# A change to a kernel

A Trainium2 kernel in raw Bass. Each change is traced through the code before it is run; then its result is given, and at the end why.

## The inputs

From the reference program:

~~~python
kernel_name = 'mk_vit_tower_d2_tok_img256_r4_e4b103'
~~~

The reference program's inputs, by name, type and shape:

~~~text
x: float32 [4, 3, 224, 224]
L0_tok_ln1_g: float32 [192]
L0_tok_ln1_b: float32 [192]
L0_tok_W1: float32 [192, 64]
L0_tok_b1: float32 [64]
L0_tok_ln2_g: float32 [64]
L0_tok_ln2_b: float32 [64]
L0_tok_Wp1: float32 [64, 64]
L0_tok_bp1: float32 [64]
L0_tok_lnp_g: float32 [64]
L0_tok_lnp_b: float32 [64]
L0_tok_Wp2: float32 [64, 64]
L0_tok_bp2: float32 [64]
L0_attn_wq: float32 [64, 64]
L0_attn_wk: float32 [64, 64]
L0_attn_wv: float32 [64, 64]
L0_attn_wa: float32 [64, 128]
L0_attn_wg: float32 [64, 64]
L0_attn_wo: float32 [64, 64]
L0_attn_gn_weight: float32 [64]
L0_attn_gn_bias: float32 [64]
L0_attn_bias: float32 [64]
L0_ffn_sW1: float32 [64, 64]
L0_ffn_sb1: float32 [64]
L0_ffn_sW2: float32 [64, 128]
L0_ffn_sb2: float32 [128]
L0_ffn_sW3: float32 [128, 64]
L0_ffn_sb3: float32 [64]
L0_ffn_eW1: float32 [4, 64, 128]
L0_ffn_eb1: float32 [4, 128]
L0_ffn_eW2: float32 [4, 128, 64]
L0_ffn_eb2: float32 [4, 64]
L0_ffn_eW3: float32 [4, 64, 64]
L0_ffn_eb3: float32 [4, 64]
L0_ffn_gW: float32 [64, 4]
L0_ffn_gb: float32 [4]
L1_attn_Q: float32 [8, 32, 64]
L1_attn_K: float32 [8, 32, 64]
L1_attn_VO: float32 [8, 64, 64]
L1_ffn_router_w: float32 [8, 64]
L1_ffn_w1: float32 [8, 64, 64]
L1_ffn_b1: float32 [8, 64]
L1_ffn_w2: float32 [8, 64, 64]
L1_ffn_b2: float32 [8, 64]
~~~

## The kernel

This version passes the check below. Parts that the changes do not touch are left out, as marked.

~~~python
from contextlib import ExitStack
import numpy as np
import concourse.bass as bass
from concourse import mybir
from concourse.alu_op_type import AluOpType as ALU
F32 = mybir.dt.float32
F32R = mybir.dt.float32r
ACT = mybir.ActivationFunctionType
AX = mybir.AxisListType
B, C, IMG, PS = 4, 3, 224, 8
NP = IMG // PS
TOK = NP * NP
HALF = TOK // 2
HCOL = NP // 2
D = 64
FEAT = C * PS * PS
KF = FEAT // 2
REP = 3
EPS = 1e-5
T = 112
NT = TOK // T
HEADS, R = 8, 32
HG = 4
NH = B * HEADS
TURN = 1
LEAD = 15
E0, E1 = 4, 8
PAIRS = E1 // 2
GT = 98
NGT = HALF // GT
NQ = 2 * NGT
HROWS = 98
OJ, OC = 2, HCOL // 2
GROUPS = 7
class Tally:
    def __init__(self, start=0):
        self.n, self.reg = start, 0
    def one(self):
        self.n += 1
        return 1
    def now(self):
        return self.reg + self.n
    def next(self):
        return self.reg + self.n + 1
def repeat(engine, start, stop, per, body):
    before = {t: t.n for t in per}
    with engine.Fori(start, stop) as i:
        for t, k in per.items():
            t.reg = (i - start) * k if start else i * k
        body(i)
        for t, k in per.items():
            assert t.n - before[t] == k, (t.n - before[t], k)
    for t, k in per.items():
        t.n, t.reg = before[t] + k * (stop - start), 0
TABLE_A = [("ident", 128), ("w1_t", FEAT), ("c64", D), ("ln1_g", 2), ("ln1_b", 2), ("b1", 1),
# ... lines 56 to 63 left out
TABLE_B = [("ident", 128), ("center", 128), ("mean", 128), ("router", R), ("mw1", PAIRS * 128),
           ("mw2", PAIRS * D), ("mb2", 128), ("sel1", E1 * 128), ("idx1", E1), ("mb1", PAIRS)]
def columns(table):
    at, out = 0, {}
    for name, n in table:
        out[name] = (at, at + n)
        at += n
    return out, at
COLS_A, WIDTH_A = columns(TABLE_A)
EARLY_A = COLS_A["wp1_t"][0]
COLS_B, WIDTH_B = columns(TABLE_B)
def build(nc, x, table_a, table_b, out):
    ctx = ExitStack()
    with ctx:
        def sem(name):
            return ctx.enter_context(nc.semaphore(name))
        def sb(stack, name, shape, dt=F32):
            return stack.enter_context(nc.sbuf_tensor(name, shape, dt))
        wb = sb(ctx, "wb", [128, WIDTH_B])
        H = sb(ctx, "H", [128, B, HALF])
# ... lines 84 to 87 left out
        VB = sb(ctx, "VB", [128, HEADS, 2 * D + 2])
        XV = sb(ctx, "XV", [T, B, NT, D])
        mx = sb(ctx, "mx", [T, 2, 2, NT])
        mxf = sb(ctx, "mxf", [T, NT])
        mhl = sb(ctx, "mhl", [T, 2 * NT], F32R)
        mT = sb(ctx, "mT", [2 * NT, T], F32R)
        reg1 = ExitStack()
        state = sb(reg1, "state", [128, B, HALF])
# ... lines 96 to 107 left out
        X = sb(patches, "X", [T, C, PS, IMG])
# ... lines 109 to 114 left out
        patches.close()
        xs0 = sb(reg1, "xs0", [128, B, TOK], F32R)
        ew1r = sb(reg1, "ew1r", [128, 2, E0, 128], F32R)
        h1 = sb(reg1, "h1", [128, E0, 2, HALF])
# ... lines 119 to 125 left out
        QKH = sb(reg1, "QKH", [128, 2, B * 2, TOK], F32R)
        QKL = sb(reg1, "QKL", [128, 2, B * 2, TOK], F32R)
        reg2 = ExitStack()
        wa = sb(reg2, "wa", [128, WIDTH_A])
        XF = sb(reg2, "XF", [D, B, TOK])
        sq = sb(reg2, "sq", [128, B, HALF])
        rs = sb(reg2, "rs", [128, HALF])
        reg2.close()
        reg2 = ExitStack()
        XVs = sb(reg2, "XVs", [T, 4, NT * D])
        VBs = sb(reg2, "VBs", [128, 4, 2 * D + 2])
        PT = sb(reg2, "PT", [T, 2, TOK])
        CT = sb(reg2, "CT", [128, HALF])
        zi = sb(reg2, "zi", [GT, NQ])
        part = sb(reg2, "part", [GT, 3, NQ * D])
        acc = sb(reg2, "acc", [GT, 2, NQ * D])
        OUT = sb(reg2, "OUT", [GT, 2 * B, NQ * D])
        sb(reg2, "past_norm", [128, 160])
        Qs = sb(reg2, "Qs", [HROWS, 4, TOK], F32R)
        Ks = sb(reg2, "Ks", [HROWS, 4, TOK], F32R)
        reg2.close()
        reg1.close()
        reg1 = ExitStack()
        sqm = sb(reg1, "sqm", [128, B, HALF])
        rsm = sb(reg1, "rsm", [128, HALF])
        wT1 = sb(reg1, "wT1", [96, B, HALF], F32R)
        mb2r = sb(reg1, "mb2r", [96, 2, 128], F32R)
        sel1r = sb(reg1, "sel1r", [96, PAIRS, 2, 128], F32R)
        gate1 = Gate(lambda n, shape, dt=F32: sb(reg1, n, shape, dt), E1)
        HX = sb(reg1, "HX", [128, B, HALF])
        g1 = sb(reg1, "g1", [128, B, PAIRS, 2, HALF])
        Y = sb(reg1, "Y", [128, B, HALF])
        OT = sb(reg1, "OT", [OJ * NP, B, 2, OC * D])
        reg1.close()
        row_store = [nc.dram_tensor(f"row_store{n}", (2, TOK), F32, kind="Internal").ap() for n in range(4)]
        P = ctx.enter_context(nc.psum_tensor("P", [128, 8, 512], F32))
        def bank(n, w=HALF):
            return P[:, n, 0:w]
        def A(name, rows=128):
            lo, hi = COLS_A[name]
            return wa[0:rows, lo:hi]
        def Bt(name, rows=128):
            lo, hi = COLS_B[name]
            return wb[0:rows, lo:hi]
        def col(name, n=0, rows=128):
            lo = COLS_A[name][0] + n
            return wa[0:rows, lo:lo + 1]
        def square_buf(S):
            return sqm if S == 5 else sq
        def rstd_buf(S):
            return rsm if S == 5 else rs
        TOK2, POOL3, GATE, MOE0, ATT, MOE1 = range(6)
        pixels_in, wa_in, wb_in = sem("pixels_in"), sem("wa_in"), sem("wb_in")
        xf_in = [sem(f"xf_in{b}") for b in range(B)]
        vec_step, act_step = sem("vec_step"), sem("act_step")
        split0, high_done, w0_split = sem("split0"), sem("high_done"), sem("w0_split")
        pair_full, pair_done, turned_full, turned_done = sem("pair_full"), sem("pair_done"), sem("turned_full"), sem("turned_done")
        gate_full, gate_used, base_ready = sem("gate_full"), sem("gate_used"), sem("base_ready")
        out_full, out_done = sem("out_full"), sem("out_done")
        w1_full, w1_ready, wp1_full, wp1_ready = sem("w1_full"), sem("w1_ready"), sem("wp1_full"), sem("wp1_ready")
        eps_set, woy_ready, sel0_ready, sel1_ready = sem("eps_set"), sem("woy_ready"), sem("sel0_ready"), sem("sel1_ready")
        stats_ready, sd_ready, xn_ready = sem("stats_ready"), sem("sd_ready"), sem("xn_ready")
        turned, xT_ready, patch_full, t0_done = sem("turned"), sem("xT_ready"), sem("patch_full"), sem("t0_done")
        vo_full, vb_ready = sem("vo_full"), sem("vb_ready")
        means_set, copied, rstd_full = sem("means_set"), sem("copied"), sem("rstd_full")
        centred, squared, var_full, rstd_ready, normed = (sem("centred"), sem("squared"), sem("var_full"),
                                                          sem("rstd_ready"), sem("normed"))
        main_full, silu_ready, h0_ready = sem("main_full"), sem("silu_ready"), sem("h0_ready")
        h_ready = sem("h_ready")
        rows_cleared = sem("rows_cleared")
        logits_out, logits_turned = sem("logits_out"), sem("logits_turned")
        logits_full, expo_in, expo_out, gates_ready = (sem("logits_full"), sem("expo_in"), sem("expo_out"),
                                                       sem("gates_ready"))
        hid_full, hid_done = sem("hid_full"), sem("hid_done")
        wbc_full, wbc_done, moe_full = sem("wbc_full"), sem("wbc_done"), sem("moe_full")
        qk_full, qk_hi, qk_lo = sem("qk_full"), sem("qk_hi"), sem("qk_lo")
        qk_raw, pool_hi, qk_split = sem("qk_raw"), sem("pool_hi"), sem("qk_split")
        xv_full, xv_done, ones_set = sem("xv_full"), sem("xv_done"), sem("ones_set")
        slot_in = [sem(f"slot_in{s}") for s in range(4)]
        value_in = [sem(f"value_in{s}") for s in range(4)]
        mrow_in = [sem(f"mrow_in{s}") for s in range(4)]
        rows_out = sem("rows_out")
        max_full, max_done, mhl_ready = sem("max_full"), sem("max_done"), sem("mhl_ready")
        turn_full, turn_done = sem("turn_full"), sem("turn_done")
        st_full, exp_done, av_done, ctx_done = sem("st_full"), sem("exp_done"), sem("av_done"), sem("ctx_done")
        proj_full, proj_done, block_done = sem("proj_full"), sem("proj_done"), sem("block_done")
        sums, grouped, summed, join_full = sem("sums"), sem("grouped"), sem("summed"), sem("join_full")
        stored = [sem(f"stored{b}") for b in range(B)]
        block = ctx.enter_context(nc.Block())
        LEAD_BANKS = (0, 1, 6)
        QK_ORDER = ((0, 0), (1, 0), (0, 1), (1, 1))
        FIRST_RING = ((4, 5), (6, 7))
        LATER_RING = ((2, 3), (4, 5))
        XV_BANK = 7
        BETWEEN = {0: ("qk", 2, 0), 1: ("qk", 2, 1), 2: ("qk", 2, 2), 3: ("qk", 2, 3), 4: ("xv", 1), 5: ("qk", 3, 0),
                   6: ("qk", 3, 1), 7: ("qk", 3, 2), 9: ("qk", 3, 3), 10: ("xv", 2), 11: ("xv", 3)}
        MOE1_BANKS = (7, 6)
        GATE_PAIRS = (4, 2)
        TANH_AT = 6
        OUT_PARTS = ((0, 4), (4, OC))
        def hid_index():
            index, n = {}, 0
            for b in range(B + 1):
                if b >= 1:
                    for p in range(E0 // 2):
                        for h in range(2):
                            index["l2", b - 1, p, h] = n
                            n += 1
                    for h in range(2):
                        index["s2", b - 1, h] = n
                        n += 1
                    index["wT", b - 1] = n
                    n += 1
# ... lines 239 to 246 left out
        HID = hid_index()
        WBC_BANKS = (5, 6)
        def hidden_pair(m):
            return 2 * (m % 2) if m < 3 * PAIRS else 0
        def wait_centred(engine, S, b):
            if S == TOK2:
                engine.wait_ge(t0_done, GROUPS)
            elif S == POOL3:
                engine.wait_ge(main_full, b + 1)
            else:
                engine.wait_ge(centred, 4 * (S - GATE) + b + 1)
        def bias_of(S):
            return biasc[:, S - POOL3:S - POOL3 + 1] if S in (POOL3, GATE, MOE0) else None
        def rows_bank(S, b):
            return bank(4 + b if S == MOE0 else b)
        def var_bank(S):
            return {TOK2: 3, MOE0: 0}.get(S, 4)
        def rstd_bank(S, b):
            return bank(4 + b if S == TOK2 else b) if S != MOE0 else rows_bank(S, b)
        def main_bank(S, b):
            return bank((4 if S == GATE else 0) + (b + 1) % B)
        LN, EXP, SILU = "natural_log", "exp_and_others", "silu_and_others"
        @block.sync
        def _(sync):
            for b in range(B):
                sync.dma_start(X[NP * b:NP * (b + 1), :, :, :].rearrange("i c p w -> i c (p w)"),
                               x[b].rearrange("c (i p) w -> i c (p w)", p=PS)).then_inc(pixels_in, 16)
            sync.wait_ge(pixels_in, 16 * B)
            sync.dma_start(wa[:, EARLY_A:WIDTH_A], table_a[:, EARLY_A:WIDTH_A]).then_inc(wb_in, 16)
            sync.dma_start(wb[:, :], table_b).then_inc(wb_in, 16)
            def features_in(b):
                sync.wait_ge(normed, 4 * ATT + b + 1)
                for h in range(2):
                    sync.dma_start(XF[:, b, h * HALF:(h + 1) * HALF],
                                   xhat[h * D:(h + 1) * D, b, :]).then_inc(xf_in[b], 16)
            def fill_stacks(i, s):
                rows = slice(s * R, (s + 1) * R)
                for dst, src in ((Qs[0:R, s, :], QKH[rows, 0, i, :]), (Qs[R:2 * R, s, :], QKH[rows, 0, i, :]),
                                 (Qs[2 * R:3 * R, s, :], QKL[rows, 0, i, :]),
                                 (Ks[0:R, s, :], QKH[rows, 1, i, :]), (Ks[R:2 * R, s, :], QKL[rows, 1, i, :]),
                                 (Ks[2 * R:3 * R, s, :], QKH[rows, 1, i, :])):
                    sync.dma_start(dst.bitcast(F32), src.bitcast(F32)).then_inc(slot_in[s], 16)
            def fill_values(b, group, s):
                sync.dma_start(XVs[:, s, :], XV[:, b, :, :].rearrange("p t d -> p (t d)")).then_inc(value_in[s], 16)
                sync.dma_start(VBs[:, s, :], VB[:, group * 4 + s, :]).then_inc(value_in[s], 16)
            def rows_to_store(i, s):
                sync.wait_ge(turn_done, 4 * i + s + 1)
                sync.dma_start(row_store[s].rearrange("r (t c) -> (r t) c", c=T), mT[:, :].bitcast(F32)).then_inc(rows_out, 16)
            def rows_to_stack(i, s):
                sync.wait_ge(rows_out, 16 * (4 * i + s) + 16)
                sync.dma_start(Qs[96:98, s, :].bitcast(F32), row_store[s]).then_inc(mrow_in[s], 16)
            features_in(0)
            sync.wait_ge(qk_lo, 4)
            fill_stacks(0, 0)
            features_in(1)
            fill_stacks(0, 1)
            features_in(2)
            features_in(3)
            for s in range(2, 4):
                fill_stacks(0, s)
            sync.wait_ge(qk_lo, 8)
            sync.wait_ge(xv_done, B)
            for s in range(4):
                fill_values(0, 0, s)
            for s in range(2):
                rows_to_store(0, s)
                rows_to_stack(0, s)
            def heads(i, b, group):
                for s in range(4):
                    on = (i + (s >= 2), (s + 2) % 4)
                    rows_to_store(*on)
                    sync.wait_ge(st_full, 7 * (4 * i + s) + 7)
                    fill_stacks(i + 1, s)
                    rows_to_stack(*on)
                    sync.wait_ge(proj_full, 4 * i + s + 1)
                    fill_values(b, group, s)
            def image(b):
                heads(2 * b, b, 1)
                sync.wait_ge(qk_split, 8 * (B - 1))
                heads(2 * b + 1, b + 1, 0)
            repeat(sync, 0, B - 1, {}, image)
            heads(2 * B - 2, B - 1, 1)
            for s in range(2, 4):
                rows_to_store(2 * B - 1, s)
                rows_to_stack(2 * B - 1, s)
            rows = out.rearrange("b (k i h j cd) d -> b i k h j (cd d)", k=REP, i=NP, h=2, j=OJ)
            for b in range(B):
                sync.wait_ge(out_done, 2 * b + 2)
                for j in range(OJ):
                    for k in range(REP):
                        sync.dma_start(rows[b, :, k, :, j, :], OT[j * NP:(j + 1) * NP, b, :, :]).then_inc(stored[b], 16)
            for b in range(B):
                sync.wait_ge(stored[b], 16 * REP * OJ)
        @block.scalar
        def _(scalar):
            scalar.dma_start(wa[:, 0:EARLY_A], table_a[:, 0:EARLY_A]).then_inc(wa_in, 16)
            steps = Tally()
            def deviations(g, p):
                scalar.wait_ge(stats_ready, g + 1)
                nc.scalar.activation(sd[:, p, :], mv[:, p, :, 1], ACT.Sqrt, bias=eps[0:T, :]).then_inc(sd_ready, 1)
            def turned_patches(g, p):
                scalar.wait_ge(turned, g + 1)
                for k in range(2):
                    nc.scalar.activation(xT[:, p, k, :], P[0:KF, 2 * p + k, 0:4 * T], ACT.Identity,
                                         bias=col("ln1_b", k, KF), scale=col("ln1_g", k, KF)).then_inc(xT_ready, 1)
            def tokens_out(g, p):
                scalar.wait_ge(patch_full, g + 1)
                nc.scalar.activation(
                    state.rearrange("p b (j i) -> p b j i", i=NP)[:, :, bass.ds(2 * g, 2), :].rearrange("p b j i -> p j b i"),
                    P[:, 4 + p, 0:2 * T].rearrange("p (j b i) -> p j b i", j=2, b=B), ACT.Identity,
                    bias=b1c[:, :]).then_inc(t0_done, 1)
            scalar.wait_ge(eps_set, 1)
            scalar.wait_ge(wa_in, 16)
            scalar.wait_ge(w1_ready, 1)
            deviations(0, 0)
            deviations(1, 1)
            turned_patches(0, 0)
            def cycle(g, p):
                deviations(g + 1, 1 - p)
                turned_patches(g, p)
                tokens_out(g - 1, 1 - p)
            def two(i):
                cycle(2 * i + 1, 1)
                cycle(2 * i + 2, 0)
# ... lines 371 to 375 left out
            def norm(S):
                nc.scalar.preload_act_table_set(LN)
                for b in range(B):
                    wait_centred(scalar, S, b)
                    nc.scalar.activation(square_buf(S)[:, b, :], state[:, b, :] if S == TOK2 else rows_bank(S, b), ACT.Square,
                                         **({} if bias_of(S) is None else dict(bias=bias_of(S)))).then_inc(squared, 1)
                scalar.wait_ge(var_full, S + 1)
                nc.scalar.activation(rstd_buf(S)[:, :], bank(var_bank(S)), ACT.Ln, bias=eps[:, :]).then_inc(act_step, steps.one())
                nc.scalar.preload_act_table_set(EXP)
                scalar.wait_ge(act_step, steps.now())
                nc.scalar.activation(rstd_buf(S)[:, :], rstd_buf(S)[:, :], ACT.Exp, scale=-0.5).then_inc(rstd_ready, 1)
# ... lines 387 to 404 left out
            def exponents(gate, n):
                src, dst = (gate.dif, gate.ex) if n == 0 else (gate.d21, gate.e21)
                nc.scalar.activation(dst, src, ACT.Exp).then_inc(expo_out, 1)
            def hidden(key, dst, func, bias=None, rows=128, width=HALF):
                k = HID[key]
                scalar.wait_ge(hid_full, k + 1)
                nc.scalar.activation(dst, P[0:rows, k % 4, 0:width], func, **({} if bias is None else dict(bias=bias)))\
                  .then_inc(hid_done, 1)
# ... lines 413 to 437 left out
            def project_high(n):
                q, g = QK_ORDER[n]
                for h in range(2):
                    scalar.wait_ge(qk_full, 2 * n + h + 1)
                    nc.scalar.activation(QKH[:, q, g, h * HALF:(h + 1) * HALF], bank(FIRST_RING[n % 2][h]), ACT.Copy)\
                      .then_inc(qk_hi, 1)
            def project_raw(b, n):
                q, g = QK_ORDER[n]
                m = 4 * (b - 1) + n
                for h in range(2):
                    scalar.wait_ge(qk_full, 8 * b + 2 * n + h + 1)
                    nc.scalar.activation(QKL[:, q, 2 * b + g, h * HALF:(h + 1) * HALF].bitcast(F32),
                                         bank(LATER_RING[m % 2][h]), ACT.Copy).then_inc(qk_raw, 1)
            def values_out(b):
                scalar.wait_ge(xv_full, b + 1)
                nc.scalar.activation(XV[:, b, :, 0:D - 1],
                                     P[0:T, XV_BANK, 0:NT * D].rearrange("p (t d) -> p t d", d=D)[:, :, 0:D - 1],
                                     ACT.Copy).then_inc(xv_done, 1)
            for n in range(4):
                project_high(n)
            for n in range(4):
                project_raw(1, n)
            values_out(0)
            for kind, *at in BETWEEN.values():
                if kind == "qk":
                    project_raw(*at)
                else:
                    values_out(*at)
            def exp_tile(k, p, first):
                scalar.wait_ge(st_full, k + 1)
                if not first:
                    scalar.wait_ge(av_done, k - 1)
                nc.scalar.activation(PT[:, p, :].rearrange("p (c n) -> p c n", c=2), P[0:T, 2 + 2 * p:4 + 2 * p, 0:HALF],
                                     ACT.Exp, scale=float(D) ** -0.5).then_inc(exp_done, 1)
            def context_out(n, first):
                scalar.wait_ge(av_done, 7 * n + 7)
                if not first:
                    scalar.wait_ge(proj_full, n)
                nc.scalar.activation(CT[:, :], bank(6), ACT.Copy).then_inc(ctx_done, 1)
            def four_heads(i, first=False):
                for s in range(4):
                    for u in range(NT):
                        n, step = 4 * i + s, 7 * s + u
                        exp_tile(7 * n + u, step % 2, first and step < 2)
                        if u == 0 and not (first and s == 0):
                            context_out(n - 1, first and s == 1)
                        if u == 6 and s == 0 and not first:
                            group_out(i - 1)
            def group_out(i):
                scalar.wait_ge(sums, 3 * i + 3)
                nc.scalar.activation(OUT[:, i, :], acc[:, 0, :], ACT.Copy).then_inc(grouped, 1)
# ... lines 489 to 493 left out
            def gelu(m):
                scalar.wait_ge(pair_full, m + 1)
                n = hidden_pair(m)
                nc.scalar.activation(g1[:, m // PAIRS, m % PAIRS, :, :], P[:, n:n + 2, 0:HALF], ACT.Gelu,
                                     bias=Bt("mb1")[:, m % PAIRS:m % PAIRS + 1]).then_inc(pair_done, 1)
            for m in range(TANH_AT):
                gelu(m)
# ... lines 501 to 504 left out
            def rows_out_of(b, part):
                c0, c1 = OUT_PARTS[part]
                scalar.wait_ge(out_full, 2 * b + part + 1)
                nc.scalar.activation(OT[:, b, :, :].rearrange("p h (c d) -> p h c d", d=D)[:, :, c0:c1, :],
                                     P[0:OJ * NP, part, 0:(c1 - c0) * 128].rearrange("p (c h d) -> p h c d", h=2, d=D),
                                     ACT.Copy).then_inc(out_done, 1)
# ... lines 511 to 525 left out
            def heads(i, first=False, final=False):
                for s, (dst, a, b_) in enumerate(((acc[:, 0, :], part[:, 0, :], part[:, 1, :]),
                                                  (acc[:, 1, :], acc[:, 0, :], part[:, 2, :]),
                                                  (acc[:, 0, :], acc[:, 1, :], part[:, 0, :]))[0:2 if final else 3], 1):
                    pool.wait_ge(proj_done, 4 * i + s + 1)
                    if s > 1:
                        pool.wait_ge(sums, 3 * i + s - 1)
                    elif not first:
                        pool.wait_ge(grouped, i)
                    nc.gpsimd.tensor_tensor(dst, a, b_, ALU.add).then_inc(sums, 1)
# ... lines 536 to 544 left out
        def _(pe):
            def mm(dst, lhsT, rhs, start=True, stop=True, **more):
                return nc.tensor.matmul(dst, lhsT, rhs, start=start, stop=stop, **more)
# ... lines 548 to 554 left out
            def turn(g, p):
                pe.wait_ge(xn_ready, g + 1)
                for q in range(4):
                    for k in range(2):
                        last = nc.tensor.transpose(P[0:KF, 2 * p + k, q * T:(q + 1) * T], xn[:, p, q, k * KF:(k + 1) * KF],
                                                   A("ident", T)[:, 0:T])
                last.then_inc(turned, 1)
            def project(g, p):
                pe.wait_ge(xT_ready, 2 * g + 2)
                for k in range(2):
                    for h in range(2):
                        last = mm(P[h * D:(h + 1) * D, 4 + p, 0:2 * T], w1c[:, k, :], xT[:, p, k, 2 * T * h:2 * T * (h + 1)],
                                  k == 0, k == 1)
                last.then_inc(patch_full, 1)
            turn(0, 0)
            pe.wait_ge(w1_ready, 1)
            def two(i):
                turn(2 * i + 1, 1)
                project(2 * i, 0)
                turn(2 * i + 2, 0)
                project(2 * i + 1, 1)
            repeat(pe, 0, 3, {}, two)
            project(6, 0)
            def norm(S, source=None, count=None, meanwhile=None):
                if source is not None:
                    for b in range(B):
                        pe.wait_ge(source, count(b))
                        mm(bank(b), Bt("center"), H[:, b, :]).then_inc(centred, 1)
                for b in range(B):
                    pe.wait_ge(squared, B * S + b + 1)
# ... lines 585 to 598 left out
            last.then_inc(vo_full, 1)
            mm(P[:, 1, 0:128], A("wp1_t"), Bt("center"))
            mm(P[:, 2, 0:128], A("wp2_t"), Bt("center"))
            mm(P[:, 2, 128:256], A("wo_t"), Bt("center"))
            for n, name in enumerate(("bp1", "bp2", "abias")):
                last = mm(P[:, 1, 128 + n:129 + n], Bt("center"), col(name))
            last.then_inc(wp1_full, 1)
            pe.wait_ge(means_set, 1)
# ... lines 607 to 617 left out
            def token_rows(b):
                if b == B - 1:
                    pe.wait_ge(act_step, GATE + 1)
                mm(main_bank(GATE, b), A("wp2"), act[:, b, :]).then_inc(main_full, 1)
# ... lines 622 to 626 left out
            for b in range(B):
                mm(bank(4 + b), Bt("center"), H[:, b, :], True, False)
            for b in range(B):
                pe.wait_ge(silu_ready, B + b + 1)
                mm(bank(4 + b), woyc[:, :], state[:, b, :], False, True).then_inc(centred, 1)
            def gated_rows(b):
                if b == B - 1:
                    pe.wait_ge(act_step, MOE0 + 1)
                mm(main_bank(MOE0, b), woy[:, :], state[:, b, :]).then_inc(main_full, 1)
            norm(MOE0, meanwhile=gated_rows)
            def logits(weights, S):
                for b in range(B):
                    pe.wait_ge(normed, 4 * S + b + 1)
                    last = mm(P[b * R:(b + 1) * R, 4, 0:HALF], weights, xhat[:, b, :])
                last.then_inc(logits_full, 1)
            def turn_logits(gate, n):
                pe.wait_ge(logits_out, n)
                for ct in range(NGT):
                    last = nc.tensor.transpose(P[0:GT, 4, ct * 128:(ct + 1) * 128], gate.lt[:, ct * GT:(ct + 1) * GT], Bt("ident"))
                last.then_inc(logits_turned, 1)
            def bank_of(key, first):
                k = HID[key]
                n, size = k % 4, 4
                if k - size >= first:
                    pe.wait_ge(hid_done, k - size + 1)
                elif k < size:
                    pe.wait_ge(h_ready, B)
                return n
            def gate_rows(n, wsp, b, full):
                for ct in range(NGT):
                    last = nc.tensor.transpose(P[0:96, n, ct * GT:(ct + 1) * GT], wsp[:, ct * B + b, :].bitcast(F32),
                                               Bt("ident", GT)[:, 0:GT])
                last.then_inc(full, 1)
            ew2 = A("ew2").rearrange("p (e n) -> p e n", e=E0)
            ew3 = A("ew3").rearrange("p (e n) -> p e n", e=E0 // 2)
            sw2 = A("sw2").rearrange("p (h n) -> p h n", h=2)
            def first_layer(b):
                mm(bank(bank_of(("s1", b), 0)), A("sw1"), xhat[:, b, :]).then_inc(hid_full, 1)
                pe.wait_ge(split0, 2 * b + 2)
                if b == 0:
                    pe.wait_ge(w0_split, 1)
                for e in range(E0):
                    for h in range(2):
                        n = bank_of(("l1", b, e, h), 0)
                        for part in range(2):
                            last = mm(bank(n), ew1r[:, part, e, :], xs0[:, b, h * HALF:(h + 1) * HALF], part == 0, part == 1)
                        last.then_inc(hid_full, 1)
            def broadcast_gate(sel, rows, n):
                if n >= 2:
                    pe.wait_ge(wbc_done, n - 1)
                mm(bank(WBC_BANKS[n % 2]), sel, rows).then_inc(wbc_full, 1)
# ... lines 678 to 712 left out
                    last = mm(P[h * D:(h + 1) * D, 7, 0:HALF], ew3[:, m // 2, :], h2[:, m // 2, h, :], False,
                              m // 2 == E0 // 2 - 1, skip_group_check=True)
                last.then_inc(moe_full, 1)
            norm(ATT, h_ready, lambda b: B + b + 1)
            qk = A("qk").rearrange("p (q g h n) -> p q g h n", q=2, g=2, h=2)
            def project_pair(b, n):
                q, g = QK_ORDER[n]
                m = 4 * (b - 1) + n
                for h in range(2):
                    if b == 0:
                        banks = FIRST_RING[n % 2]
                        if n >= 2:
                            pe.wait_ge(qk_lo, 2 * (n - 2) + h + 1)
                    else:
                        banks = LATER_RING[m % 2]
                        if m >= 2:
                            pe.wait_ge(qk_raw, 2 * (m - 2) + h + 1)
                        elif m == 1:
                            pe.wait_ge(qk_lo, 5 + h)
                    rows = slice(h * D, (h + 1) * D)
                    mm(bank(banks[h]), qk[rows, q, g, h, :], xhat[rows, b, :]).then_inc(qk_full, 1)
            def turn_values(b):
                pe.wait_ge(xf_in[b], 32)
                if b == 0:
                    pe.wait_ge(qk_lo, 8)
                else:
                    pe.wait_ge(xv_done, b)
                if b >= 2:
                    pe.wait_ge(turn_done, 1)
                for t in range(NT):
                    last = nc.tensor.transpose(P[0:T, XV_BANK, t * D:(t + 1) * D], XF[:, b, t * T:(t + 1) * T],
                                               A("ident", D)[:, 0:D])
                last.then_inc(xv_full, 1)
            pe.wait_ge(normed, 4 * ATT + 1)
            for n in range(4):
                project_pair(0, n)
            pe.wait_ge(normed, 4 * ATT + B)
            for n in range(4):
                project_pair(1, n)
            turn_values(0)
            pe.wait_ge(ones_set, 1)
            def max_tile(i, s, t, c, lead=None):
                if t == 0 and c == 0:
                    pe.wait_ge(slot_in[s], 96 * (i + 1))
                if lead is None:
                    pe.wait_ge(max_done, 14 * (4 * i + s) + 2 * t + c - 1)
                    n = c
                else:
                    n = LEAD_BANKS[lead % 3]
                    if lead >= 3:
                        pe.wait_ge(max_done, lead - 2)
                mm(P[0:T, n, 0:HALF], Qs[0:96, s, t * T:(t + 1) * T], Ks[0:96, s, c * HALF:(c + 1) * HALF]).then_inc(max_full, 1)
            def max_turn(i, s):
                pe.wait_ge(mhl_ready, 4 * i + s + 1)
                nc.tensor.transpose(P[0:2 * NT, 7, 0:T], mhl[:, :].bitcast(F32), Bt("ident", T)[:, 0:T]).then_inc(turn_full, 1)
            def score_tile(i, s, u, p, first):
                k = 7 * (4 * i + s) + u
                if u == 0:
                    pe.wait_ge(mrow_in[s], 16 * (i + 1))
                if not first:
                    pe.wait_ge(exp_done, k - 1)
                for c in range(2):
                    last = mm(P[0:T, 2 + 2 * p + c, 0:HALF], Ks[:, s, u * T:(u + 1) * T], Qs[:, s, c * HALF:(c + 1) * HALF])
                last.then_inc(st_full, 1)
            def context_tile(i, s, u, p, first):
                n = 4 * i + s
                if u == 0:
                    pe.wait_ge(value_in[s], 32 * (i + 1))
                    if not first:
                        pe.wait_ge(ctx_done, n)
                pe.wait_ge(exp_done, 7 * n + u + 1)
                for h in range(2):
                    last = mm(P[h * D:(h + 1) * D, 6, 0:HALF], XVs[:, s, u * D:(u + 1) * D], PT[:, p, h * HALF:(h + 1) * HALF],
                              u == 0, u == NT - 1, skip_group_check=True)
                last.then_inc(av_done, 1)
            def head_out(i, s, first, bank1_used):
                n = 4 * i + s
                pe.wait_ge(ctx_done, n + 1)
                if not first:
                    pe.wait_ge(proj_done, n)
                if not (isinstance(n, int) and n > NH - 3):
                    pe.wait_ge(turn_done, n + 3)
                W = D + 1
                for k in range(NGT):
                    tokens = CT[:, k * GT:(k + 1) * GT]
                    if k < NGT - 1:
                        mm(P[0:GT, 7, 2 * k * W:2 * (k + 1) * W], tokens, VBs[:, s, :])
                mm(P[0:GT, 7, 6 * W:7 * W], tokens, VBs[:, s, 0:W])
                pe.wait_ge(max_done, bank1_used)
                mm(P[0:GT, 1, HALF:HALF + W], tokens, VBs[:, s, W:2 * W]).then_inc(proj_full, 1)
            def four_heads(i, first=False, final=False):
                for s in range(4):
                    for u in range(NT):
                        step = 7 * s + u
                        ahead = step + LEAD
# ... lines 808 to 827 left out
            for j in range(LEAD):
                if j == 8:
                    pe.wait_ge(xv_done, 2)
                    max_turn(0, 0)
                for c in range(2):
                    max_tile(0, j // 7, j % 7, c, 2 * j + c)
                if j in BETWEEN:
                    kind, *at = BETWEEN[j]
                    if kind == "qk":
                        project_pair(*at)
                    else:
                        turn_values(*at)
            pe.wait_ge(xv_done, B)
            pe.wait_ge(qk_raw, 8 * (B - 1))
            four_heads(0, first=True)
# ... lines 843 to 846 left out
            for b in range(B):
                pe.wait_ge(summed, b + 1)
                for k in range(NGT):
                    for h in range(2):
                        last = mm(P[h * D:(h + 1) * D, 2 + b, k * GT:(k + 1) * GT], OUT[:, 2 * b, (2 * k + h) * D:(2 * k + h + 1) * D],
                                  Bt("ident", GT)[:, 0:GT])
                last.then_inc(join_full, 1)
            norm(MOE1, h_ready, lambda b: 2 * B + b + 1)
            mw1 = Bt("mw1").rearrange("p (e n) -> p e n", e=PAIRS)
            mw2 = Bt("mw2").rearrange("p (e n) -> p e n", e=PAIRS)
            def hidden_layer(m):
                if m >= 2:
                    pe.wait_ge(pair_done, m - 1 if m <= 3 * PAIRS else m)
                for h in range(2):
                    rows = slice(h * D, (h + 1) * D)
                    last = mm(bank(hidden_pair(m) + h), mw1[rows, m % PAIRS, :], xhat[rows, m // PAIRS, :])
                last.then_inc(pair_full, 1)
# ... lines 864 to 876 left out
            def turn_out(b, part):
                if part == 0:
                    pe.wait_ge(h_ready, 3 * B + b + 1)
                if b == 0:
                    pe.wait_ge(pair_done, B * PAIRS)
                else:
                    pe.wait_ge(out_done, 2 * b + part - 1)
                c0, c1 = OUT_PARTS[part]
                for c in range(c0, c1):
                    w = OJ * NP
                    last = nc.tensor.transpose(P[0:w, part, (c - c0) * 128:(c - c0 + 1) * 128], Y[:, b, c * w:(c + 1) * w], Bt("ident"))
                last.then_inc(out_full, 1)
            logits(Bt("router"), MOE1)
            for m in range(2):
                hidden_layer(m)
# ... lines 892 to 925 left out
        def _(vector):
            steps = Tally()
            def own():
                vector.wait_ge(vec_step, steps.now())
# ... lines 930 to 934 left out
            def pixels(g, q):
                return X.rearrange("p c r w -> p (c r) w")[:, :, bass.ds((q // 2 * HCOL + 2 * g + q % 2) * PS, PS)]
            def stats(g, p):
                for q in range(4):
                    nc.vector.bn_stats(bst[:, p, q, :], pixels(g, q)).then_inc(vec_step, steps.one())
            def moments(g, p):
                for q in range(4):
                    last = nc.vector.bn_aggr(mv[:, p, q, :], bst[:, p, q, :])
                last.then_inc(stats_ready, 1)
            def apply(g, p):
                vector.wait_ge(sd_ready, g + 1)
                nc.vector.reciprocal(ri[:, p, :], sd[:, p, :]).then_inc(vec_step, steps.one())
                own()
                for q in range(4):
                    last = nc.vector.tensor_scalar(xn[:, p, q, :].rearrange("p (r w) -> p r w", w=PS), pixels(g, q),
                                                   mv[:, p, q, 0:1], ri[:, p, q:q + 1], ALU.subtract, ALU.mult)
                last.then_inc(xn_ready, 1)
# ... lines 952 to 961 left out
            def cycle(g, p):
                stats(g + 1, 1 - p)
                apply(g, p)
                moments(g + 1, 1 - p)
            def two(i):
                cycle(2 * i + 1, 1)
                cycle(2 * i + 2, 0)
# ... lines 969 to 971 left out
            def split_weights(hi, lo, w):
                nc.vector.tensor_copy(hi, w).then_inc(vec_step, steps.one())
                own()
                return nc.vector.tensor_tensor(lo, w, hi.bitcast(F32), ALU.subtract)
# ... lines 976 to 996 left out
            def first_operands():
                vector.wait_ge(wb_in, 32)
                own()
                nc.vector.tensor_copy(means[:, 0:2], Bt("mean")[:, 0:128:D]).then_inc(vec_step, steps.one())
                for h in range(2):
                    last = nc.vector.tensor_copy(spread[h * D:(h + 1) * D, :], Bt("sel1", D)[:, 0:128])
                last.then_inc(means_set, 1)
                vector.wait_ge(vo_full, 1)
# ... lines 1005 to 1025 left out
            def tokenizer_out():
                for b in range(B):
                    vector.wait_ge(main_full, B + b + 1)
                    nc.vector.tensor_scalar(H[:, b, :], main_bank(GATE, b), col("bp2"), None, ALU.add).then_inc(h0_ready, 1)
            def gate_out():
                vector.wait_ge(h0_ready, B)
                for b in range(B):
                    vector.wait_ge(main_full, 3 * B + b + 1)
                    nc.vector.scalar_tensor_tensor(H[:, b, :], main_bank(MOE0, b), col("abias"), H[:, b, :], ALU.add, ALU.add)\
                      .then_inc(h_ready, 1)
            norm(GATE, tokenizer_out)
            norm(MOE0, gate_out)
            def tt(o, a, b_, op):
                nc.vector.tensor_tensor(o, a, b_, op).then_inc(vec_step, steps.one())
                own()
            def reduce(o, a, op):
                nc.vector.tensor_reduce(o, a, AX.X, op).then_inc(vec_step, steps.one())
                own()
            def low_part(xs, split, b):
                for h in range(2):
                    vector.wait_ge(high_done, 2 * b + h + 1)
                    cols = slice(h * HALF, (h + 1) * HALF)
                    nc.vector.tensor_tensor(xs[D:128, b, cols], xhat[h * D:(h + 1) * D, b, :], xs[0:D, b, cols].bitcast(F32),
                                            ALU.subtract).then_inc(split, 1)
            def copy_logits(gate, n):
                vector.wait_ge(logits_full, n)
                nc.vector.tensor_copy(gate.lt[:, :], bank(4)).then_inc(logits_out, 1)
            def gating(gate, E, bias, idx, pair_softmax, asked, meanwhile):
                N = B * NGT * 2
                wide = [GT, N, E]
                def over(r):
                    return r.unsqueeze(2).broadcast_to(wide)
# ... lines 1058 to 1118 left out
            def times_gate(n, buf):
                vector.wait_ge(wbc_full, n + 1)
                nc.vector.tensor_tensor(buf, bank(WBC_BANKS[n % 2]), buf, ALU.mult).then_inc(wbc_done, 1)
# ... lines 1122 to 1128 left out
            for n, (q, g) in enumerate(QK_ORDER):
                for h in range(2):
                    cols = (slice(None), q, g, slice(h * HALF, (h + 1) * HALF))
                    vector.wait_ge(qk_hi, 2 * n + h + 1)
                    nc.vector.tensor_tensor(QKL[cols], bank(FIRST_RING[n % 2][h]), QKH[cols].bitcast(F32), ALU.subtract)\
                      .then_inc(qk_lo, 1)
            def row_max(i, s, t, c, n=None):
                vector.wait_ge(max_full, 14 * (4 * i + s) + 2 * t + c + 1)
                nc.vector.tensor_reduce(mx[:, s % 2, c, t:t + 1], bank(c if n is None else n)[0:T, :], AX.X, ALU.max)\
                  .then_inc(max_done, 1)
            def minus_max(i, s, part_):
                if part_ == 0:
                    vector.wait_ge(max_done, 14 * (4 * i + s) + 14)
                    nc.vector.tensor_tensor(mxf[:, :], mx[:, s % 2, 0, :], mx[:, s % 2, 1, :], ALU.max).then_inc(vec_step, steps.one())
                elif part_ == 1:
                    own()
                    nc.vector.tensor_scalar(mhl[:, 0:NT], mxf[:, :], -1.0, None, ALU.mult).then_inc(vec_step, steps.one())
                else:
                    own()
                    nc.vector.scalar_tensor_tensor(mhl[:, NT:2 * NT], mxf[:, :], -1.0, mhl[:, 0:NT].bitcast(F32),
                                                   ALU.mult, ALU.subtract).then_inc(mhl_ready, 1)
            def max_rows(i, s):
                vector.wait_ge(turn_full, 4 * i + s + 1)
                nc.vector.tensor_copy(mT[:, :], P[0:2 * NT, 7, 0:T]).then_inc(turn_done, 1)
            def divide_block(i, s, tile, first=False):
                if tile is None:
# ... lines 1155 to 1165 left out
            def divide(i, s):
                got = P[0:GT, 7, 0:(NQ - 1) * (D + 1)].rearrange("p (t d) -> p t d", d=D + 1)
                nc.vector.reciprocal(zi[:, 0:NQ - 1], got[:, :, D]).then_inc(vec_step, steps.one())
                own()
                nc.vector.tensor_tensor(part[:, s % 3, 0:(NQ - 1) * D].rearrange("p (t d) -> p t d", d=D), got[:, :, 0:D],
                                        zi[:, 0:NQ - 1].unsqueeze(2).broadcast_to([GT, NQ - 1, D]), ALU.mult).then_inc(proj_done, 1)
            def image_sum(b):
                vector.wait_ge(grouped, 2 * b + 2)
                nc.vector.tensor_tensor(OUT[:, 2 * b, :], OUT[:, 2 * b, :], OUT[:, 2 * b + 1, :], ALU.add).then_inc(summed, 1)
            def four_heads(i, first=False, final=False):
                for s in range(4):
                    for u in range(NT):
                        ahead = 7 * s + u + LEAD
                        more = not (final and ahead >= 28)
# ... lines 1180 to 1221 left out
            def operands():
                nc.vector.tensor_copy(sel1r[:, :, :, :], Bt("sel1", 96).rearrange("p (e h n) -> p e h n", e=PAIRS, h=2))\
                  .then_inc(sel1_ready, 1)
                split_weights(mb2r[:, 0, :], mb2r[:, 1, :], Bt("mb2", 96)).then_inc(sel1_ready, 1)
            norm(MOE1, operands)
            copy_logits(gate1, 2)
            def route():
                N, E = B * NGT * 2, E1
                gate, idx = gate1, Bt("idx1", GT).unsqueeze(1).broadcast_to([GT, N, E])
                def over(r):
                    return r[:, :].unsqueeze(2).broadcast_to([GT, N, E])
# ... lines 1233 to 1269 left out
            def block_sum(b):
                vector.wait_ge(moe_full, B + b + 1)
                vector.wait_ge(base_ready, b + 1)
                order = "p (j c i) -> p c j i"
                nc.vector.tensor_tensor(Y[:, b, :].rearrange("p (c j i) -> p c j i", c=OC, j=OJ),
                                        bank(MOE1_BANKS[b % 2]).rearrange(order, c=OC, j=OJ),
                                        HX[:, b, :].rearrange(order, c=OC, j=OJ), ALU.add).then_inc(h_ready, 1)
# ... lines 1277 to 1284 left out
class Gate:
    def __init__(self, tile, E):
        N = B * NGT * 2
        wide = {n: tile(f"gate{E}_{n}", [GT, N, E]) for n in ("a", "dif", "ex", "p", "s1", "s2")}
        flat = {n: tile(f"gate{E}_{n}", [GT, N]) for n in ("m", "v1", "v2", "d21", "e21")}
        self.a, self.p, self.s1, self.s2 = wide["a"], wide["p"], wide["s1"], wide["s2"]
        self.dif, self.ex = wide["dif"][:, :, :], wide["ex"][:, :, :]
        self.m, self.v1, self.v2 = flat["m"], flat["v1"], flat["v2"]
        self.d21, self.e21 = flat["d21"][:, :], flat["e21"][:, :]
        self.lt = tile(f"gate{E}_lt", [128, HALF])
        self.wsp = tile(f"gate{E}_wsp", [GT, B * NGT, 96], F32R)
def kernel(**inputs):
# ... lines 1297 to 1303 left out
    def table(cols, width, blocks):
        t = np.zeros((128, width), np.float32)
        for name, value in blocks.items():
            lo, hi = cols[name]
            t[0:value.shape[0], lo:hi] = value.reshape(value.shape[0], hi - lo)
        return t
    def diag(w):
        m = np.zeros((128, 2 * w.shape[1]), np.float32)
        m[0:D, 0:w.shape[1]] = w
        m[D:128, w.shape[1]:] = w
        return m
    def side(w):
        m = np.zeros((128, 2, w.shape[1]), np.float32)
        m[0:D, 0] = w
        m[D:128, 1] = w
        return m
    def padded(w):
        return np.concatenate([w, np.zeros((128, R - w.shape[1]), np.float32)], 1)
    def stacked(w):
        return np.concatenate([w, w])
    def pair_selectors(E):
        m = np.zeros((96, E // 2, 2, 128), np.float32)
        for p in range(E // 2):
            for h in range(2):
                for e in range(2):
                    for r in (0, 32):
                        m[r + h * E + 2 * p + e, p, h, e * D:(e + 1) * D] = 1
        return m
    def twice(v):
        return np.concatenate([v, v]).reshape(128, 1)
    def features(v):
        v = v.reshape(PS * PS, C, -1).transpose(1, 0, 2).reshape(2, KF, -1)
        return v.transpose(1, 0, 2)
    def gate_biases(v):
        E = v.shape[0]
        m = np.zeros((96, 128), np.float32)
        for h in range(2):
            for r in (0, 32):
                m[r + h * E:r + (h + 1) * E, h * D:(h + 1) * D] = v
        return m
# ... lines 1344 to 1350 left out
    qk = np.stack([np.stack([side(w[4 * g:4 * g + 4].reshape(4 * R, D).T) for g in range(2)], 1)
                   for w in (a["L1_attn_Q"], a["L1_attn_K"])], 1)
    common = {"ident": eye, "center": diag(np.eye(D, dtype=np.float32) - ones), "mean": diag(ones)}
    table_a = table(COLS_A, WIDTH_A, {"ident": eye,
        "w1_t": features(tok["W1"]).transpose(2, 1, 0), "c64": common["center"][0:D, 0:D], "wp1_t": diag(tok["Wp1"].T), "wp2_t": diag(tok["Wp2"].T), "wo_t": diag(gate["wo"].T), "wp2": diag(tok["Wp2"]),
# ... lines 1356 to 1359 left out
        "sel0": pair_selectors(E0), "gb": np.tile(moe0["gb"], (128, 2)),
        "idx0": np.tile(np.arange(E0, 0, -1, dtype=np.float32), (128, 1)),
# ... lines 1362 to 1368 left out
    table_b = table(COLS_B, WIDTH_B, common | {
        "router": padded(diag(moe1["router_w"].T)), "mw1": stacked(moe1["w1"].transpose(1, 0, 2)),
        "mw2": moe1["w2"].reshape(PAIRS, 128, D).transpose(1, 0, 2), "mb2": gate_biases(moe1["b2"]),
        "sel1": pair_selectors(E1), "idx1": np.tile(np.arange(E1, 0, -1, dtype=np.float32), (128, 1)),
# ... lines 1373 to 1375 left out
    aps = [nc.dram_tensor(n, v.shape, F32, kind="ExternalInput").ap() for n, v in arrays.items()]
    result = nc.dram_tensor("out", (B, REP * TOK, D), F32, kind="ExternalOutput").ap()
# ... lines 1378 to 1381 left out
~~~

## The check

Each version is built for the chip and then run in the instruction-level simulator with its race detector on. The run must end, and the outputs must be finite and agree with the reference within bounds. A version can fail by a data race, a semaphore race, a deadlock, NaN or inf, wrong values, a read of memory that it has not written, or a refusal by the build. The simulator fills memory that was never written with NaN and refuses most reads of bytes that still belong to an earlier tile.

## Change 1, to the kernel above

~~~diff
--- before.py
+++ after.py
@@ -157,7 +157,6 @@
         Y = sb(reg1, "Y", [128, B, HALF])
         OT = sb(reg1, "OT", [OJ * NP, B, 2, OC * D])
         reg1.close()
-        row_store = [nc.dram_tensor(f"row_store{n}", (2, TOK), F32, kind="Internal").ap() for n in range(4)]
         P = ctx.enter_context(nc.psum_tensor("P", [128, 8, 512], F32))
         def bank(n, w=HALF):
             return P[:, n, 0:w]
@@ -204,7 +203,6 @@
         slot_in = [sem(f"slot_in{s}") for s in range(4)]
         value_in = [sem(f"value_in{s}") for s in range(4)]
         mrow_in = [sem(f"mrow_in{s}") for s in range(4)]
-        rows_out = sem("rows_out")
         max_full, max_done, mhl_ready = sem("max_full"), sem("max_done"), sem("mhl_ready")
         turn_full, turn_done = sem("turn_full"), sem("turn_done")
         st_full, exp_done, av_done, ctx_done = sem("st_full"), sem("exp_done"), sem("av_done"), sem("ctx_done")
@@ -289,12 +287,10 @@
             def fill_values(b, group, s):
                 sync.dma_start(XVs[:, s, :], XV[:, b, :, :].rearrange("p t d -> p (t d)")).then_inc(value_in[s], 16)
                 sync.dma_start(VBs[:, s, :], VB[:, group * 4 + s, :]).then_inc(value_in[s], 16)
-            def rows_to_store(i, s):
+            def rows_to_stack(i, s):
                 sync.wait_ge(turn_done, 4 * i + s + 1)
-                sync.dma_start(row_store[s].rearrange("r (t c) -> (r t) c", c=T), mT[:, :].bitcast(F32)).then_inc(rows_out, 16)
-            def rows_to_stack(i, s):
-                sync.wait_ge(rows_out, 16 * (4 * i + s) + 16)
-                sync.dma_start(Qs[96:98, s, :].bitcast(F32), row_store[s]).then_inc(mrow_in[s], 16)
+                for r in range(2):
+                    sync.dma_start(Qs[96 + r:97 + r, s, :].bitcast(F32), mT[r * NT:(r + 1) * NT, :].bitcast(F32)).then_inc(mrow_in[s], 16)
             features_in(0)
             sync.wait_ge(qk_lo, 4)
             fill_stacks(0, 0)
@@ -304,20 +300,18 @@
             features_in(3)
             for s in range(2, 4):
                 fill_stacks(0, s)
-            sync.wait_ge(qk_lo, 8)
-            sync.wait_ge(xv_done, B)
-            for s in range(4):
+            sync.wait_ge(xv_done, 1)
+            fill_values(0, 0, 0)
+            rows_to_stack(0, 0)
+            for s in range(1, 4):
                 fill_values(0, 0, s)
-            for s in range(2):
-                rows_to_store(0, s)
-                rows_to_stack(0, s)
+            rows_to_stack(0, 1)
             def heads(i, b, group):
                 for s in range(4):
                     on = (i + (s >= 2), (s + 2) % 4)
-                    rows_to_store(*on)
+                    rows_to_stack(*on)
                     sync.wait_ge(st_full, 7 * (4 * i + s) + 7)
                     fill_stacks(i + 1, s)
-                    rows_to_stack(*on)
                     sync.wait_ge(proj_full, 4 * i + s + 1)
                     fill_values(b, group, s)
             def image(b):
@@ -327,7 +321,6 @@
             repeat(sync, 0, B - 1, {}, image)
             heads(2 * B - 2, B - 1, 1)
             for s in range(2, 4):
-                rows_to_store(2 * B - 1, s)
                 rows_to_stack(2 * B - 1, s)
             rows = out.rearrange("b (k i h j cd) d -> b i k h j (cd d)", k=REP, i=NP, h=2, j=OJ)
             for b in range(B):
@@ -741,7 +734,7 @@
                     pe.wait_ge(turn_done, 1)
                 for t in range(NT):
                     last = nc.tensor.transpose(P[0:T, XV_BANK, t * D:(t + 1) * D], XF[:, b, t * T:(t + 1) * T],
-                                               A("ident", D)[:, 0:D])
+                                               Bt("ident", D)[:, 0:D])
                 last.then_inc(xv_full, 1)
             pe.wait_ge(normed, 4 * ATT + 1)
             for n in range(4):
@@ -768,7 +761,7 @@
             def score_tile(i, s, u, p, first):
                 k = 7 * (4 * i + s) + u
                 if u == 0:
-                    pe.wait_ge(mrow_in[s], 16 * (i + 1))
+                    pe.wait_ge(mrow_in[s], 32 * (i + 1))
                 if not first:
                     pe.wait_ge(exp_done, k - 1)
                 for c in range(2):
~~~

### Trace

1. Hunks in order.
- `row_store` (DRAM) goes.
- Semaphore `rows_out` goes.
- `rows_to_store` and the old `rows_to_stack` become one function: two DMAs per head, `mT[r * NT:(r + 1) * NT, :]` to `Qs[96 + r:97 + r, s, :]`, each adding 16 to `mrow_in[s]`.
- The sync prologue drops `qk_lo, 8` and `xv_done, B`. It now waits `xv_done, 1`, fills value slot 0, moves head 0's rows, fills slots 1 to 3, then moves head 1's rows.
- In `heads`, the stack write moves ahead of the `st_full` wait.
- The tail loop loses its store call.
- `turn_values` reads its identity from `wb` instead of `wa`.
- `score_tile` waits for `32 * (i + 1)`.

2. Row contents. `mT` is [14, 112]: rows 0 to 6 hold the high parts and rows 7 to 13 the low parts. The old store wrote `(r t) c` into a (2, 784) buffer. For r=0 the new source is mT[0:7], 784 elements, into Qs row 96; for r=1 it is mT[7:14] into row 97. The order t*112+c is the same. The source starts at partition 0 or 7 in dim 0 and the destination is one partition at 96 or 97, so neither side steps partitions in a later dim. Both sides are viewed as F32, so there is no cast. The operand shapes differ, [1, 784] against [7, 112], with equal counts. The Trainium skill does not say that a DMA needs equal shapes, and no printed line settles the builder's view. Some doubt over a refusal stays.

3. Counts on `mrow_in[s]`. Each slot now gets 32 per round. Round i=0 needs 32, i=4 needs 160, and the last, i=7, needs 256. The DMA page of the Trainium skill warns that two DMAs in flight on one semaphore can fill each other's counts. Here the wait is for the full sum of both, so neither DMA can be missing. Could the next round's increments arrive before PE's wait for this round? The next write to the same slot comes four heads later, behind the `st_full` waits of intervening heads, which PE posts after passing its wait. The threshold is sound.

4. Does the single `mT` lose a guard when `rows_out` goes? `max_rows` waits only for `turn_full`, so the guard is on PE. Formerly `mrow_in` implied that the store had finished reading `mT`; now `mrow_in` at 32 implies that both direct reads have finished. With TURN 1, head 1's turn falls at step 1 of head 0, and step 0 is where `score_tile` waits for `mrow_in[0]`. The order of those two calls lies in the omitted part of `four_heads`, which the diff does not touch. The chain through `mrow_in` carries the same fact as before.

5. Does the earlier Qs write hit a live reader? In `heads(i)`, slot s, the moved head is m = 4i+s+2, slot (s+2)%4.
- First trip: m=2, slot 2, with no earlier score reader.
- Middle, i=3, s=0: m=14, previous user of the slot head 10. `st_full` for head 10 (7*10+7=77) was waited in `heads(2)` at s=2.
- Final `heads(6)`, s=3: m=29, previous user 25, waited at s=1.
- Tail: heads 30 and 31 write slots 2 and 3, whose previous users 26 and 27 were waited in `heads(6)`.

`fill_stacks` writes rows 0 to 95 only, disjoint from 96 and 97. Closed by `sync.wait_ge(st_full, 7 * (4 * i + s) + 7)`.

6. Can the new prologue hang? `xv_done` 1 comes from `turn_values(0)`, which needs `xf_in[0]` and `qk_lo` 8; neither needs value slots. Sync then waits `turn_done` 1. PE reaches `max_turn(0, 0)` at j=8 after `xv_done` 2, from `turn_values(1)` at j=4. Tiles j=0 to 6 need slot 0 and j=7 needs slot 1, both filled already. `turn_values(2)` waits `turn_done` 1, which Vector supplies without sync. Head 0's `score_tile` needs `mrow_in[0]` and its context needs `value_in[0]`, both issued before sync blocks on `turn_done` 2. No cycle shows in the printed lines.

7. The removed `qk_lo, 8`. PE's `turn_values(0)` waits for `qk_lo` 8 before `xv_full`, and ACT's `values_out(0)` follows, so `xv_done` 1 carries it.

8. The removed `xv_done, B`. XVs and VBs reuse the bytes of `wa`. XVs is 4*7*64*4 = 7168 bytes, columns 0 to 1791; VBs is 2080 bytes, columns 1792 to 2311. Slot 0 covers columns 0 to 447 and 1792 to 1921. The `ident` columns 0 to 63 were read by later `turn_values`; `Bt("ident", D)[:, 0:D]` moves that read out. `wb` was loaded long before (`wb_in, 32`), and `turn_values` takes the same 64 by 64 identity.

9. What else in `wa` is read after `xv_done` 1? `qk`, 2*2*2*128 = 1024 columns, by `project_pair` for images 2 and 3. Slot 0 is unordered against all of those; slots 1 to 3 come after `turn_done` 1, hence after all but `project_pair(3, 3)` at j=9. A conflict needs `qk` inside the covered columns below 2312. Its place in TABLE_A is left out. The printed start is ident, w1_t, c64 and small columns; columns 0 to 383 are thus not `qk`. `past_norm` pads to 44384 bytes ahead of Qs, against 4*WIDTH_A + 20384 for the old region; if that pad is needed to clear it, `wa` is several thousand columns wide and has room for `qk` beyond 2312. No printed line proves or refutes the overlap.

10. XF lies after `wa`. Its exact base is unprinted, but the pad sizing of step 9 suggests roughly 23 KB, well above byte 9248 where VBs ends. Later buffers PT, CT and OUT are first written behind `st_full`, and PE posts that only after `xv_done, B`. The moved early writes are only XVs and VBs.

11. Are XV's bytes ready? `values_out(0)` writes columns 0 to 62 of each block; column 63 needs another writer, plausibly the one behind `ones_set`. PE waits `ones_set` after `turn_values(0)`, so the old `xv_done, B` carried that wait through PE, while `xv_done` 1 does not. If Vector writes the column ahead of its `qk_lo` loop, `qk_lo` 8 covers it; if Pool writes it, order must come from an earlier chain. The writer is left out. A race is possible here but not shown. VB was built long before, behind `vb_ready`.

12. Weighing. The row transfer, counts, slot reuse and start order hold. The riskiest access is `fill_values(0, 0, 0)` behind `xv_done` 1: the identity reads on the reused bytes are removed by the `Bt` line, while `qk` placement and the ones column rest on unseen lines. No fault is established by the printed code. The forecast is a pass, with a data race as the chief alternative and a build refusal over shapes after it.

Verdict before the run: it passes the check (chance of passing: 60 in 100).

### Result

The version passed the check. It also gave the right result on a Trainium2 chip.

## Why change 1 passed

A near version failed with a semaphore race:

~~~text
SemaphoreRace: SP (I-110) waits for semaphore $183 rows_out >= 16, which can be met by SP (I-107) (incremented it to 16) and also by SP (I-108) (incremented it to 32): on hardware the wait may pass after either.
~~~

From that version to this one (the hunks that bear on the fault; 3 others are left out):

~~~diff
--- before.py
+++ after.py
@@ -205,5 +204,4 @@
         value_in = [sem(f"value_in{s}") for s in range(4)]
         mrow_in = [sem(f"mrow_in{s}") for s in range(4)]
-        rows_out = sem("rows_out")
         max_full, max_done, mhl_ready = sem("max_full"), sem("max_done"), sem("mhl_ready")
         turn_full, turn_done = sem("turn_full"), sem("turn_done")
@@ -290,12 +288,8 @@
                 sync.dma_start(XVs[:, s, :], XV[:, b, :, :].rearrange("p t d -> p (t d)")).then_inc(value_in[s], 16)
                 sync.dma_start(VBs[:, s, :], VB[:, group * 4 + s, :]).then_inc(value_in[s], 16)
-            def rows_to_store(i, s):
+            def rows_to_stack(i, s):
                 sync.wait_ge(turn_done, 4 * i + s + 1)
                 for r in range(2):
-                    sync.dma_start(Qs[96 + r:97 + r, s, :].bitcast(F32),
-                                   mT[r * NT:(r + 1) * NT, :].bitcast(F32)).then_inc(rows_out, 16)
-            def rows_to_stack(i, s):
-                sync.wait_ge(rows_out, 16 * (4 * i + s) + 16)
-                sync.dma_start(Qs[96:98, s, :].bitcast(F32), row_store[s]).then_inc(mrow_in[s], 16)
+                    sync.dma_start(Qs[96 + r:97 + r, s, :].bitcast(F32), mT[r * NT:(r + 1) * NT, :].bitcast(F32)).then_inc(mrow_in[s], 16)
             features_in(0)
             sync.wait_ge(qk_lo, 4)
@@ -307,18 +301,16 @@
             for s in range(2, 4):
                 fill_stacks(0, s)
-            sync.wait_ge(qk_lo, 8)
-            sync.wait_ge(xv_done, B)
-            for s in range(4):
+            sync.wait_ge(xv_done, 1)
+            fill_values(0, 0, 0)
+            rows_to_stack(0, 0)
+            for s in range(1, 4):
                 fill_values(0, 0, s)
-            for s in range(2):
-                rows_to_store(0, s)
-                rows_to_stack(0, s)
+            rows_to_stack(0, 1)
             def heads(i, b, group):
                 for s in range(4):
                     on = (i + (s >= 2), (s + 2) % 4)
-                    rows_to_store(*on)
+                    rows_to_stack(*on)
                     sync.wait_ge(st_full, 7 * (4 * i + s) + 7)
                     fill_stacks(i + 1, s)
-                    rows_to_stack(*on)
                     sync.wait_ge(proj_full, 4 * i + s + 1)
                     fill_values(b, group, s)
@@ -771,5 +762,5 @@
                 k = 7 * (4 * i + s) + u
                 if u == 0:
-                    pe.wait_ge(mrow_in[s], 16 * (i + 1))
+                    pe.wait_ge(mrow_in[s], 32 * (i + 1))
                 if not first:
                     pe.wait_ge(exp_done, k - 1)
~~~

The most exposed place is the head's row transfer: two DMAs now raise one semaphore, with no order between them. The line that keeps it right is `pe.wait_ge(mrow_in[s], 32 * (i + 1))`. Each head adds 16 + 16 to `mrow_in[s]`, so round 0 needs 32 and round 7 needs 256: both rows must have landed. The next round cannot fill the count early. For slot 0, head 4's rows are issued only after sync's `st_full` waits for heads 0 and 1, and PE posts those after passing head 0's wait.

The near version already had two DMAs per head, each adding 16 to `rows_out`, but waited for `16 * (4 * i + s) + 16`. Its message says the wait for 16 can be met by I-107 or by I-108; these are the two row DMAs of head 0, the first two to raise `rows_out`. The wait could then pass with one row missing. The near version also still copied `row_store[s]` over rows 96 and 97, though its printed DMAs no longer wrote that buffer.

The rule is in the message: a wait must not be satisfiable by either of two increments when the one it did not count is ordered neither after the wait nor after the increments it counted. The Trainium skill's DMA page agrees: only the full sum shows that both transfers have landed.

The trace in hindsight. The forecast was right. Step 3 decided it: 32 per round against a threshold of `32 * (i + 1)`, with rounds kept apart by `st_full`. One sentence of step 10 is false: the moved early writes are not only XVs and VBs, since `rows_to_stack(0, 0)` now also writes head 0's rows of `Qs` behind `turn_done` 1 and no longer behind `xv_done, B`. The run showed no fault from it.

Step 4 rested on the left-out call order in `four_heads`, step 9 on the unprinted place of `qk` in TABLE_A, step 10 on a guess from the `past_norm` padding, and step 11 on the unprinted writer of column 63 of `XV`.

The build's acceptance settles step 2's doubt about a [1, 784] destination fed from [7, 112]. The detector reported no race from `fill_values(0, 0, 0)` behind `xv_done` 1, so the doubts of steps 9 and 11 did not become failures in the simulator; the separate chip run gave right values, which does not prove every ordering.

To carry over. When one DMA is split in two on the same semaphore, with no order between the two, check that each wait asks for the full sum of both increments, and that the next round's increments are ordered after that wait or after the increments it counted.
